# A change to a kernel

A Trainium2 kernel in raw Bass. Each change is traced through the code before it is run; then its result is given, and at the end why.

## The inputs

From the reference program:

~~~python
kernel_name = 'mk_macaron_d2_jaxref_r8_6e0142'
~~~

The reference program's inputs, by name, type and shape:

~~~text
L0_attn_x: float32 [8, 256, 128]
L0_attn_ln_gamma: float32 [128]
L0_attn_ln_beta: float32 [128]
L0_attn_w_qkv: float32 [128, 3072]
L0_attn_w_out: float32 [1024, 128]
L0_attn_b_out: float32 [128]
L0_ffn_ew: float32 [6, 3]
L0_ffn_act_w: float32 [6]
L0_ffn_We: float32 [20, 128, 128]
L0_ffn_be: float32 [20, 128]
L0_ffn_Wq: float32 [6, 128, 128]
L0_ffn_Wk: float32 [6, 128, 128]
L0_ffn_Wv: float32 [6, 128, 128]
L0_ffn_Wo: float32 [6, 128, 128]
L0_ffn_ln_g: float32 [128]
L0_ffn_ln_b: float32 [128]
L1_attn_in_proj_w: float32 [512, 128]
L1_attn_conv1d_w: float32 [256, 1, 4]
L1_attn_conv1d_bias: float32 [256]
L1_attn_x_proj_w: float32 [96, 256]
L1_attn_dt_proj_w: float32 [256, 64]
L1_attn_dt_proj_b: float32 [256]
L1_attn_A_log: float32 [256, 16]
L1_attn_D: float32 [256]
L1_attn_conv1db_w: float32 [256, 1, 4]
L1_attn_conv1db_bias: float32 [256]
L1_attn_x_projb_w: float32 [96, 256]
L1_attn_dt_projb_w: float32 [256, 64]
L1_attn_dt_projb_b: float32 [256]
L1_attn_A_b_log: float32 [256, 16]
L1_attn_D_b: float32 [256]
L1_attn_out_proj_w: float32 [128, 256]
L1_attn_fft_conv_w: float32 [512, 512, 5]
L1_attn_fft_conv_b: float32 [512]
L1_ffn_gate_w: float32 [128, 8]
L1_ffn_w1: float32 [8, 128, 64]
L1_ffn_w2: float32 [8, 64, 128]
L1_ffn_w3: float32 [8, 128, 64]
~~~

## The kernel

This version passes the check below. Parts that the changes do not touch are left out, as marked.

~~~python
from contextlib import ExitStack
import numpy as np
import concourse.bass as bass
from concourse import mybir
F32 = mybir.dt.float32
ALU = mybir.AluOpType
ACT = mybir.ActivationFunctionType
AX = mybir.AxisListType
P = 128
D = 128
B, N = 8, 256
TOK = B * N
TT = TOK // P
NODES = 6
HEADS, DH = 8, 16
SLOT = 32
GROUP = P // SLOT
NG = HEADS // GROUP
# ... lines 19 to 21 left out
def node_sources(c):
    nsrc = min(c + 1, 5)
    first = c - nsrc
    edge = sum(min(i + 1, 5) for i in range(c))
    return (c, first + 1, first + nsrc // 2 + 1), (edge + nsrc - 1, edge, edge + nsrc // 2)
class Kernel:
    def __init__(self, nc, d, ctx):
        self.nc, self.d, self.ctx, self.sems = nc, d, ctx, {}
        self.x = self.sb("x", [P, TT, D])
        self.xT = self.sb("xT", [P, TOK])
        self.ident = self.sb("ident", [P, P])
        self.eps = self.sb("eps", [P, 1])
        self.eps6 = self.sb("eps6", [P, 1])
    def sb(self, name, shape, ctx=None, dt=F32):
        return (ctx or self.ctx).enter_context(self.nc.sbuf_tensor(f"sb_{name}", shape, dt))
    def psum(self, name, shape, ctx, dt=F32):
        return ctx.enter_context(self.nc.psum_tensor(f"ps_{name}", shape, dt))
# ... lines 39 to 42 left out
        if id(ctx) not in self.sems:
# ... lines 44 to 47 left out
def load_phase(k, gb):
    nc = k.nc
    with ExitStack() as ctx:
        loaded = k.sem("loaded", ctx)
# ... lines 52 to 62 left out
def norm_phase(k, tag, times=1, affine=None):
    nc = k.nc
    with ExitStack() as ctx:
# ... lines 66 to 70 left out
        tp = k.psum(f"{tag}_tp", [P, 4, 512], ctx)
# ... lines 72 to 122 left out
class FfnWeights:
    def __init__(self, k, ctx):
        self.wq = k.sb("ffn_wq", [P, NODES, D], ctx)
        self.wk = k.sb("ffn_wk", [P, NODES, D], ctx)
        self.wv = k.sb("ffn_wv", [P, NODES, D], ctx)
        self.we = k.sb("ffn_we", [P, NODES, D], ctx)
        self.wo = k.sb("ffn_wo", [P, NODES, D], ctx)
        self.bq = k.sb("ffn_bq", [P, NODES], ctx)
        self.bk = k.sb("ffn_bk", [P, NODES], ctx)
        self.bo = k.sb("ffn_bo", [P, NODES], ctx)
        self.identb = k.sb("ffn_identb", [P, P], ctx, BF16)
        self.hot = k.sb("ffn_hot", [P, HEADS], ctx)
def ffn_prepare(k, w):
    nc, d = k.nc, k.d
    with ExitStack() as ctx:
# ... lines 138 to 140 left out
        wv = k.sb("prep_wv", [P, NODES, D], ctx)
        wo = k.sb("prep_wo", [P, NODES, D], ctx)
# ... lines 143 to 151 left out
        loaded = k.sem("prep_loaded", ctx)
# ... lines 153 to 204 left out
class Item:
    def __init__(self, c, b, parity):
        self.c, self.b, self.parity = c, b, parity
        self.n = b + B * c
# ... lines 209 to 214 left out
        for back in range(STAGES):
# ... lines 216 to 224 left out
    for late in range(1, STAGES):
        step(*[None] * late, *[Item(NODES - 1, B - 1 - i, (1 + i) % 2) for i in range(STAGES - late)])
def ffn_phase(k, w, tag):
    nc, d = k.nc, k.d
    with ExitStack() as ctx:
# ... lines 230 to 232 left out
        stack = k.sb(f"{tag}_stack", [P, 2, 2, HEADS, N], ctx, BF16)
# ... lines 234 to 236 left out
        mx = k.sb(f"{tag}_mx", [P, 2, HEADS], ctx)
        mr = k.sb(f"{tag}_mr", [P, 2, HEADS], ctx)
        mp = k.sb(f"{tag}_mp", [P, 2, 3, HEADS], ctx, BF16)
        pt = k.sb(f"{tag}_pt", [P, 2, NG, 2, GROUP, N], ctx)
        cs = k.sb(f"{tag}_cs", [P, NG, N], ctx)
        rsum = k.sb(f"{tag}_rsum", [P, NG, 2, GROUP], ctx)
# ... lines 243 to 262 left out
            def step(f, a, m, t):
                if not f:
                    return
                out = scr[f.parity]
                here = 16 * (f.n + 1)
                sp.wait_ge(s["p3_sb"], here)
                sp.dma_start(out.rearrange("t p n -> p t n"), parts[:, f.parity, :, :]).then_inc(s["scr_in"], 16)
                for g in range(NG):
                    if f.later(2):
                        sp.wait_ge(s["st_ps"], 4 * f.n - 6 + 2 * g)
                    if g == 0:
                        sp.wait_ge(s["scr_in"], here)
                    row = 0
                    for n in RUNS:
                        src = bass.AP(out.tensor, g * GROUP * N,
                                      [[HEADS * N, n * DH], [(6 - n) * P * N, 2], [N, GROUP], [1, N]])
                        sp.dma_start(stack[row:row + n * DH, f.parity, :, g * GROUP:(g + 1) * GROUP, :], src)\
                            .then_inc(s[f"stack{g}"], 16)
                        row += n * DH
            ffn_schedule(sp, step)
        @block.tensor
        def _(pe):
            def scores(a, j):
                g, half, pair = j // 4, j // 2 % 2, j % 2
                if j % 4 == 0:
                    pe.wait_ge(s[f"stack{g}"], 16 * len(RUNS) * (a.n + 1))
                if a.later(1) or j >= 2:
                    pe.wait_ge(s["mx_sb"], a.n * 8 + (j - 1))
                if a.later(1) and j == 0:
                    pe.wait_ge(s["mc_sb"], a.n)
                for h in range(2):
                    last = nc.tensor.matmul(s_bank[j % 2][:, h, :],
                                            stack[0:ROWS, a.parity, 0, g * GROUP + pair * 2 + h, half * P:(half + 1) * P],
                                            stack[0:ROWS, a.parity, 1, g * GROUP + pair * 2 + h, :], start=True, stop=True)
                last.then_inc(s["s_ps"], 1)
            def scores_t(m, i):
                g, half = divmod(i, 2)
# ... lines 300 to 305 left out
            def context(t, g):
                pe.wait_ge(s["pt_sb"], t.n * 4 + 2 * g + 2)
                for half in range(2):
                    for h in range(GROUP):
                        last = nc.tensor.matmul(act_bank[h * SLOT:(h + 1) * SLOT, g * N:(g + 1) * N],
                                                v[:, t.parity, half, g * GROUP + h, :],
                                                pt[:, t.parity, g, half, h, :], start=half == 0, stop=half == 1,
                                                tile_position=(0, h * SLOT))
                last.then_inc(s["ctx_ps"], 1)
# ... lines 315 to 332 left out
            def step(f, a, m, t):
# ... lines 334 to 354 left out
                if t:
                    if m:
                        pe.wait_ge(s["v_sb"], m.n + 1)
# ... lines 358 to 395 left out
        def _(dve):
# ... lines 397 to 404 left out
            def step(f, a, m, t):
                if m:
                    dve.wait_ge(s["mx_sb"], m.n * 8 + 8)
                    nc.vector.tensor_scalar(mp[:, :, 0, :], mx[:, :, :], -1.0, None, ALU.mult).then_inc(s["m1_sb"], 1)
# ... lines 409 to 414 left out
                    nc.vector.tensor_tensor(mp[:, :, 2, :], mr[:, :, :], mp[:, :, 1, :], ALU.subtract).then_inc(s["mp_sb"], 1)
                if f:
                    first_rest(f)
                if m:
                    dve.wait_ge(s["mc_sb"], m.n + 1)
                    nc.vector.tensor_copy(stack[ROWS:ROWS + MAXROWS, m.parity, 0, :, :],
                                          mrow[ROWS:ROWS + MAXROWS, :].rearrange("p (o n) -> p o n", o=1)
                                          .broadcast_to([MAXROWS, HEADS, N])).then_inc(s["m_sb"], 1)
# ... lines 423 to 425 left out
                if t:
                    dve.wait_ge(s["ct_ps"], t.n + 1)
                    ct = mix_bank[:, :].rearrange("p (g a h e) -> p g a h e", g=NG, a=2, h=GROUP)
                    nc.vector.reciprocal(rsum[:, :, :, :], ct[:, :, :, :, SUMROW]).then_inc(s["rsum_sb"], 1)
# ... lines 430 to 436 left out
                for j in range(8):
                    if a:
                        g, half, pair = j // 4, j // 2 % 2, j % 2
                        dve.wait_ge(s["s_ps"], a.n * 8 + j + 1)
                        head = g * GROUP + pair * 2
                        nc.vector.tensor_reduce(mx[:, half, head:head + 2], s_bank[j % 2][:, :, :], AX.X, ALU.max)\
                            .then_inc(s["mx_sb"], 1)
                    if t and j == 5:
                        dve.wait_ge(s["out_ps"], t.n + 1)
                        nc.vector.tensor_scalar(slice_of(nodes[t.c + 1], t), mix_bank[:, 0:N], w.bo[:, t.c:t.c + 1], None,
                                                ALU.add).then_inc(s["node_sb"], 1)
            nc.vector.memset(stack[ROWS:P, :, :, :, :], 0.0).then_inc(s["rows_set"], 1)
# ... lines 449 to 455 left out
        def _(pool):
            def step(f, a, m, t):
                if m:
                    if m.later(2):
                        pool.wait_ge(s["v_ps"], m.n - 1)
                    wait_inputs(pool, m)
                    nc.gpsimd.tensor_copy(vsrc[:, m.parity, :], slice_of(nodes[node_sources(m.c)[0][2]], m))\
                        .then_inc(s["vsrc_sb"], 1)
                if f:
                    pool.wait_ge(s["p2_sb"], f.n + 1)
                    nc.gpsimd.tensor_tensor(parts[:, f.parity, 2:4, :], r1[:, :, :], parts[:, f.parity, 1:5:3, :], ALU.subtract)\
                        .then_inc(s["p3_sb"], 16)
# ... lines 468 to 472 left out
        def _(act):
            def step(f, a, m, t):
                if m:
                    act.wait_ge(s["v_ps"], m.n + 1)
                    nc.scalar.activation(v[:, m.parity, :, :, 0:DH],
                                         act_bank[:, 0:N].rearrange("p (a h e) -> p a h e", a=2, h=HEADS),
                                         ACT.Copy).then_inc(s["v_sb"], 1)
                if f:
# ... lines 481 to 483 left out
                    for i, bias in enumerate((w.bq, w.bk)):
                        last = nc.scalar.activation(parts[:, f.parity, 5 * i, :], mix_bank[:, i * N:(i + 1) * N], ACT.Identity,
                                                    bias=bias[:, f.c:f.c + 1])
# ... lines 487 to 498 left out
                for i in range(4):
                    if m:
                        g, half = divmod(i, 2)
                        act.wait_ge(s["st_ps"], m.n * 4 + i + 1)
                        nc.scalar.activation(pt[:, m.parity, g, half, :, :], t_bank[i % 2][:, :, :], ACT.Exp)\
                            .then_inc(s["pt_sb"], 1)
                    if t and i == 1:
                        act.wait_ge(s["cb_ps"], t.n + 1)
                        nc.scalar.activation(cf[:, :], act_bank[:, 0:N], ACT.Copy).then_inc(s["cf_sb"], 1)
# ... lines 508 to 511 left out
def ffn_end(k, tag, node, banks):
    nc = k.nc
    with ExitStack() as ctx:
# ... lines 515 to 520 left out
        loaded = k.sem(f"{tag}_gb_loaded", ctx)
# ... lines 522 to 527 left out
        def _(sp):
            sp.dma_start(gb[:, :, :], k.d["ln_gb"].partition_broadcast(P)).then_inc(loaded, 16)
# ... lines 530 to 539 left out
        def _(act):
            for g in range(TT // 4):
                act.wait_ge(tok_ps, g + 1)
                flat = banks[g // 2][:, :, :].rearrange("p a n -> p (a n)")
                nc.scalar.activation(y[:, 4 * g:4 * g + 4, :].rearrange("p t d -> p (t d)"),
                                     flat[:, (g % 2) * 512:(g % 2 + 1) * 512], ACT.Copy).then_inc(tok_sb, 1)
            act.wait_ge(step_done, 2 * TT)
            nc.scalar.activation(sd[:, :], mv[:, :, 1], ACT.Sqrt, bias=k.eps6[:, :]).then_inc(sd_done, 1)
        @block.vector
        def _(dve):
# ... lines 550 to 558 left out
                nc.vector.bn_aggr(mv[:, t, :], stats[:, t, :]).then_inc(step_done, 1)
            dve.wait_ge(loaded, 16)
            chained(nc.vector.tensor_scalar(gb[:, :, :], gb[:, :, :], 0.5, None, ALU.mult), 2 * TT + 1)
            chained(nc.vector.tensor_tensor(y[:, :, :], y[:, :, :], mv[:, :, 0:1].broadcast_to([P, TT, D]), ALU.subtract),
                    2 * TT + 2)
            dve.wait_ge(sd_done, 1)
            chained(nc.vector.reciprocal(rs[:, :], sd[:, :]), 2 * TT + 3)
            chained(nc.vector.tensor_tensor(y[:, :, :], y[:, :, :],
                                            rs[:, :].rearrange("p (t o) -> p t o", o=1).broadcast_to([P, TT, D]), ALU.mult),
                    2 * TT + 4)
            chained(nc.vector.tensor_tensor(y[:, :, :], y[:, :, :], gb[:, 0:1, :].broadcast_to([P, TT, D]), ALU.mult),
                    2 * TT + 5)
            chained(nc.vector.tensor_tensor(y[:, :, :], y[:, :, :], gb[:, 1:2, :].broadcast_to([P, TT, D]), ALU.add),
# ... lines 572 to 629 stand in the diff
                sp.dma_start(t[tuple([slice(None)] * len(t.shape))], d[n]).then_inc(s["loaded"], 16)
# ... lines 631 to 777 stand in the diff
    EH = EXPERTS * HID
    CH = EH // P
    with ExitStack() as ctx:
        wg = k.sb(f"{tag}_wg", [P, EXPERTS], ctx)
        w1 = k.sb(f"{tag}_w1", [P, EH], ctx)
        w3 = k.sb(f"{tag}_w3", [P, EH], ctx)
        w2 = k.sb(f"{tag}_w2", [P, CH, D], ctx)
        lg = k.sb(f"{tag}_lg", [P, TT, EXPERTS], ctx)
        mx = k.sb(f"{tag}_mx", [P, TT], ctx)
        tot = k.sb(f"{tag}_tot", [P, TT], ctx)
        best = k.sb(f"{tag}_best", [P, TT, 8], ctx)
        rest = k.sb(f"{tag}_rest", [P, TT, EXPERTS], ctx)
        gate = k.sb(f"{tag}_gate", [P, TT, EXPERTS], ctx)
        xb = k.sb(f"{tag}_xb", [P, 2, P], ctx)
# ... lines 792 to 795 left out
        a1 = [k.psum(f"{tag}_a1{i}", [P, EH], ctx) for i in range(2)]
        a3 = [k.psum(f"{tag}_a3{i}", [P, EH], ctx) for i in range(2)]
        tp = [k.psum(f"{tag}_tp{i}", [P, CH, P], ctx) for i in range(2)]
# ... lines 799 to 813 left out
        def _(sp):
            for t, n in loads:
                sp.dma_start(t[tuple([slice(None)] * len(t.shape))], d[n]).then_inc(s["loaded"], 16)
        @block.tensor
        def _(pe):
            pe.wait_ge(s["loaded"], 16 * len(loads))
# ... lines 820 to 823 left out
            def up(t, p):
                pe.wait_ge(s["xb_sb"], t + 1)
# ... lines 826 to 828 left out
                nc.tensor.matmul(a3[p][:, :], xb[:, p, :], w3[:, :], start=True, stop=True).then_inc(s["a_ps"], 1)
            def turn(t, p):
                pe.wait_ge(s["h_sb"], t + 1)
                for c in range(CH):
                    last = nc.tensor.transpose(tp[p][:, c, :], h[:, p, c * P:(c + 1) * P], k.ident[:, :])
                last.then_inc(s["tp_ps"], 1)
            def down(t, p):
                pe.wait_ge(s["hT_sb"], t + 1)
                if later(t, 1):
                    pe.wait_ge(s["x_sb"], t - 1)
# ... lines 839 to 841 left out
            def two(pair):
# ... lines 843 to 858 left out
        def _(pool):
            def fetch(t, p):
                if later(t, 1):
                    pool.wait_ge(s["a_ps"], t - 1)
                nc.gpsimd.tensor_copy(xb[:, p, :], k.xT[:, bass.ds(t * P, P)] if not isinstance(t, int)
                                      else k.xT[:, t * P:(t + 1) * P]).then_inc(s["xb_sb"], 1)
            def multiply(t, p):
                pool.wait_ge(s["g_sb"], t + 1)
                if later(t, 1):
                    pool.wait_ge(s["tp_ps"], t - 1)
                nc.gpsimd.tensor_tensor(h[:, p, :], u1[:, p, :], u3[:, p, :], ALU.mult).then_inc(s["h_sb"], 1)
            def two(pair):
# ... lines 871 to 882 left out
        def _(act):
            act.wait_ge(s["chain"], 2)
            nc.scalar.activation(lg[:, :, :], lg[:, :, :], ACT.Exp).then_inc(s["exp_sb"], 1)
            def step(t, p):
                act.wait_ge(s["u_sb"], t + 1)
                nc.scalar.activation(u1[:, p, :], u1[:, p, :], ACT.Silu).then_inc(s["g_sb"], 1)
                act.wait_ge(s["tp_ps"], t + 1)
                nc.scalar.activation(hT[:, p, :, :], tp[p][:, :, :], ACT.Copy).then_inc(s["hT_sb"], 1)
            schedule(act, step)
        @block.vector
        def _(dve):
# ... lines 894 to 916 left out
            def finish(t, p):
                dve.wait_ge(s["y_ps"], t + 1)
                xs = k.x[:, bass.ds(t, 1), :] if not isinstance(t, int) else k.x[:, t:t + 1, :]
                yv = yp[p][:, 0:D].rearrange("p (o d) -> p o d", o=1)
                nc.vector.scalar_tensor_tensor(xs, yv, 0.5, xs, ALU.mult, ALU.add).then_inc(s["x_sb"], 1)
            def scale(t, p):
# ... lines 923 to 931 left out
            def two(pair):
# ... lines 933 to 950 left out
class Seq:
    def __init__(self, b, parity):
        self.b, self.parity = b, parity
# ... lines 954 to 963 left out
def mamba_phase(k):
    nc, d = k.nc, k.d
    with ExitStack() as ctx:
# ... lines 967 to 982 left out
        xb = k.sb("mb_xb", [P, 2, N], ctx)
# ... lines 984 to 1039 left out
        def _(pe):
            def project(f, slot):
# ... lines 1042 to 1073 left out
            def frequency(m, slot):
                seen = m.b * FREQ
                def turn(n, bank, fn):
                    since(pe, "f_sb", seen + max(n - 1, 0))
                    fn(f_bank[bank]).then_inc(s["f_ps"], 1)
# ... lines 1079 to 1156 left out
            def project_out(o, f, m):
                pe.wait_ge(s["yt_sb"], o.b + 1)
                if f:
                    pe.wait_ge(s["sz_sb"], f.b + 1)
                elif m:
                    pe.wait_ge(s["u_sb"], 2 * m.b + 2)
                else:
                    pe.wait_ge(s["x_sb"], o.b)
                for half in range(2):
                    for c in range(DC):
                        last = nc.tensor.matmul(w_bank[:, 0, half * P:(half + 1) * P], yf[:, c, half * P:(half + 1) * P],
                                                wop[:, c, :], start=c == 0, stop=c == DC - 1)
                last.then_inc(s["o_ps"], 1)
            def step(f, m, o):
                for slot in range(8):
                    if m:
                        spread(m, slot)
                        frequency(m, slot)
                    if o and slot == 0:
                        total(o, UNITS - 1)
                    if m and slot:
                        total(m, slot - 1)
                    if f:
                        project(f, slot)
                    if o and slot == OUT_SLOT:
                        project_out(o, f, m)
# ... lines 1183 to 1187 left out
        def _(act):
# ... lines 1189 to 1223 left out
            def decay(m, un, chunks=range(DC)):
# ... lines 1225 to 1228 left out
                for c in chunks:
                    for i in range(SG):
                        n = g * SG + i
                        last = nc.scalar.activation(da[:, un % 2, c, i, 1:N], dl[:, m.parity, r, c, 1:N], ACT.Exp,
                                                    scale=an[:, r, c, n:n + 1])
# ... lines 1234 to 1267 left out
            def step(f, m, o):
# ... lines 1269 to 1275 left out
                for slot in range(8):
# ... lines 1277 to 1282 left out
                    if o and slot == 1:
                        act.wait_ge(s["mv_sb"], DC * (o.b + 1))
                        nc.scalar.activation(sd[:, :], mv[:, :, 1], ACT.Sqrt, bias=k.eps[:, :]).then_inc(s["sd_sb"], 1)
# ... lines 1286 to 1289 left out
            act.wait_ge(s["loaded"], 16 * len(loads))
            nc.scalar.activation(an[:, :, :, :], an[:, :, :, :], ACT.Exp).then_inc(s["an_exp"], 1)
            act.wait_ge(s["consts"], 1)
            act.wait_ge(s["zeroed"], 3)
            mamba_schedule(act, step)
        @block.vector
        def _(dve):
            def front(f, slot):
# ... lines 1298 to 1314 left out
                elif slot in (3, 5):
# ... lines 1316 to 1320 left out
                    nc.vector.tensor_tensor(bcr[:, :], w_bank[:, 0, :], bc[:, f.parity, r, :], ALU.subtract).then_inc(s["bcr_sb"], 1)
# ... lines 1322 to 1370 left out
            def energy(o):
                dve.wait_ge(s["f_sb"], FREQ * (o.b + 1))
                nc.vector.tensor_tensor(vv[:, :, :], sq[:, :, 0:N], sq[:, :, N:2 * N], ALU.add).then_inc(s["sq2_sb"], 1)
            def gather(o):
                n = o.b + 1
                nc.vector.tensor_reduce(zo[:, :], sz[:, o.parity, :, :], AX.X, ALU.max).then_inc(s["zmax"], 1)
                dve.wait_ge(s["zmax"], 2 * n - 1)
                nc.vector.tensor_scalar(nzo[:, :], zo[:, :], -1.0, None, ALU.mult).then_inc(s["zmax"], 1)
# ... lines 1379 to 1381 left out
                dve.wait_ge(s["v_sb"], n)
# ... lines 1383 to 1390 left out
                nc.vector.tensor_tensor(yf[:, :, :], yf[:, :, :], yr[:, :, ::-1], ALU.add).then_inc(s["ysum_sb"], 1)
                dve.wait_ge(s["ysum_sb"], n)
                dve.wait_ge(s["st_sb"], DC * n)
                nc.vector.tensor_tensor(yf[:, :, :], yf[:, :, :], sz[:, o.parity, :, :], ALU.mult).then_inc(s["ym_sb"], 1)
                for c in range(DC):
                    nc.vector.bn_aggr(mv[:, c, :], st[:, c, :]).then_inc(s["mv_sb"], 1)
            def combine(o):
                n = o.b + 1
                dve.wait_ge(s["sd_sb"], n)
                nc.vector.reciprocal(rs[:, :], sd[:, :]).then_inc(s["rs_sb"], 1)
# ... lines 1401 to 1407 left out
                nc.vector.tensor_tensor(yf[:, :, :], yf[:, :, :], vv[:, :, :], ALU.add).then_inc(s["yt_sb"], 1)
            def add_output(o):
                dve.wait_ge(s["o_ps"], o.b + 1)
                xs = k.x[:, bass.ds(o.b * 2, 2), :] if not isinstance(o.b, int) else k.x[:, 2 * o.b:2 * o.b + 2, :]
                nc.vector.tensor_tensor(xs, xs, w_bank[:, 0, :].rearrange("p (t e) -> p t e", t=2), ALU.add)\
                    .then_inc(s["x_sb"], 1)
            def step(f, m, o):
                if o:
                    energy(o)
                for slot in range(8):
                    if m:
                        scan(m, slot)
                        if slot == SU:
                            collect(m, 0)
                    if o:
                        if slot == 0:
                            gather(o)
                        elif slot == 1:
                            combine(o)
                        elif slot == OUT_SLOT:
                            add_output(o)
                    if f:
                        front(f, slot)
            nc.vector.memset(da[:, :, :, :, 0:1], 0.0).then_inc(s["zeroed"], 1)
            nc.vector.memset(xp[:, :, :, 0:TAPS - 1], 0.0).then_inc(s["zeroed"], 1)
            nc.vector.memset(fc[:, :, :], 0.0).then_inc(s["zeroed"], 1)
            dve.wait_ge(s["an_exp"], 1)
            nc.vector.tensor_scalar(an[:, :, :, :], an[:, :, :, :], -1.0, None, ALU.mult).then_inc(s["consts"], 1)
# ... lines 1436 to 1439 left out
        def _(pool):
            def step(f, m, o):
                if f:
                    if positive(f.b - 1):
                        pool.wait_ge(s["z_ps"], f.b - 1)
                        pool.wait_ge(s["f_ps"], (f.b - 2) * FREQ + 1)
                    xs = k.xT[:, bass.ds(f.b * N, N)] if not isinstance(f.b, int) else k.xT[:, f.b * N:(f.b + 1) * N]
                    nc.gpsimd.tensor_copy(xb[:, f.parity, :], xs).then_inc(s["xb_sb"], 1)
                if m:
                    for un in range(UNITS):
                        n = m.b * UNITS + un + 1
                        hb = h[:, un % 2, :, :, :]
                        pool.wait_ge(s["hc_sb"], n)
                        nc.gpsimd.tensor_tensor(hb[:, :, 0:2, :], hb[:, :, 0:2, :], hb[:, :, 2:4, :], ALU.add)\
                            .then_inc(s["half_sb"], 1)
                        pool.wait_ge(s["half_sb"], n)
                        nc.gpsimd.tensor_tensor(hb[:, :, 0, :], hb[:, :, 0, :], hb[:, :, 1, :], ALU.add).then_inc(s["hs_sb"], 1)
# ... lines 1457 to 1467 left out
def program(nc, d, phases=PHASES):
    with ExitStack() as ctx:
# ... lines 1470 to 1474 left out
        for n, phase in enumerate(phases):
# ... lines 1476 to 1484 left out
            elif phase == "attn":
                attn_phase(k)
            elif phase.startswith("moe"):
                moe_phase(k, f"m{n}")
            else:
                mamba_phase(k)
        store_phase(k)
        weights.close()
def layout(i):
    f = np.float32
    a = {n: np.asarray(v) for n, v in i.items()}
    x = a["L0_attn_x"].reshape(TT, P, D).transpose(1, 0, 2)
    edges = np.array([node_sources(c)[1] for c in range(NODES)])
    we = a["L0_ffn_We"][edges]
# ... lines 1499 to 1510 stand in the diff
    inverse = np.concatenate([np.concatenate([cos2, sin2], 1), np.concatenate([-sin2, cos2], 1)]) / N
    m = {n: a["L1_attn_" + n] for n in ("conv1d_w", "conv1db_w", "conv1d_bias", "conv1db_bias", "x_proj_w", "x_projb_w", "dt_proj_w",
                                        "dt_projb_w", "dt_proj_b", "dt_projb_b", "A_log", "A_b_log", "D", "D_b", "fft_conv_w")}
    def both(forward, backward):
        v = np.stack([m[forward], m[backward]])
        return v.reshape(2, DC, P, *v.shape[2:]).transpose(2, 0, 1, *range(3, v.ndim + 1))
    xpw = np.zeros((P, 2, DC, 2, P), f)
    for r, n in enumerate(("x_proj_w", "x_projb_w")):
        wt = m[n].T.reshape(DC, P, DT_RANK + 2 * STATE).transpose(1, 0, 2)
        for i in range(3):
            xpw[:, r, :, 0, i * 2 * STATE:(i + 1) * 2 * STATE] = wt[:, :, DT_RANK:]
        xpw[:, r, :, 1, :DT_RANK] = wt[:, :, :DT_RANK]
    dtw = np.zeros((P, 2, CH_I), f)
    dtw[:DT_RANK] = np.stack([m["dt_proj_w"].T, m["dt_projb_w"].T], 1)
    w13 = {n: a[f"L1_ffn_{n}"].transpose(1, 0, 2).reshape(D, EXPERTS * HID) for n in ("w1", "w3")}
    return {
        "x": x,
        "ident": np.eye(P, dtype=f),
        "weT": we.transpose(3, 1, 0, 2),
        "weq": we[:, 0].transpose(1, 0, 2),
        "wq": by_dim(a["L0_ffn_Wq"]),
        "wk": by_dim(a["L0_ffn_Wk"]),
        "wv": a["L0_ffn_Wv"].transpose(1, 0, 2),
        "wo": a["L0_ffn_Wo"].transpose(1, 0, 2),
        "be": a["L0_ffn_be"][edges].transpose(2, 1, 0),
        "ew": np.broadcast_to(a["L0_ffn_ew"].T, (P, 3, NODES)),
# ... lines 1537 to 1545 stand in the diff
        "cvw": both("conv1d_w", "conv1db_w")[:, :, :, 0],
        "cvb": both("conv1d_bias", "conv1db_bias"),
        "xpw": xpw,
        "dtw": dtw,
        "dtb": both("dt_proj_b", "dt_projb_b"),
        "alog": both("A_log", "A_b_log"),
        "dp": both("D", "D_b"),
        "wop": rows(a["L1_attn_out_proj_w"].T),
        "pick": ((slot % (2 * STATE) == np.arange(2 * STATE)) & (slot < 6 * STATE)).astype(f),
        "fa": rows(np.concatenate([cos2, -sin2], 1)).astype(f),
        "gm": rows(np.concatenate([cos2, -sin2, sin2], 1)).reshape(P, DC, 3, CH_I).astype(f),
        "gi": rows(inverse).astype(f),
        "cw": m["fft_conv_w"].transpose(1, 2, 0).reshape(XC_CH, P, FREQ_TAPS, 2 * CH_I).transpose(1, 0, 2, 3),
        "cb": a["L1_attn_fft_conv_b"].reshape(XC_CH, P).T,
# ... lines 1560 to 1562 left out
        "w2": a["L1_ffn_w2"].reshape(EXPERTS * HID // P, P, D).transpose(1, 0, 2),
        "ln_gb": np.stack([a["L0_ffn_ln_g"], a["L0_ffn_ln_b"]]),
# ... lines 1565 to 1577 left out
~~~

## The check

Each version is built for the chip and then run in the instruction-level simulator with its race detector on. The run must end, and the outputs must be finite and agree with the reference within bounds. A version can fail by a data race, a semaphore race, a deadlock, NaN or inf, wrong values, a read of memory that it has not written, or a refusal by the build. The simulator fills memory that was never written with NaN and refuses most reads of bytes that still belong to an earlier tile. The race detector takes semaphore waits and drains, with what follows from them, as order. Queue order serves between TensorE's matmuls and transposes, except in the row-tile case below; on another engine it does not order a compute instruction's write after an earlier compute instruction's read, whatever the distance. It also counts as data races, when nothing orders them, two engines on one PSUM bank and 32-partition quadrant, reads included; two matmuls from different row tiles of one tiling mode into one bank and quadrant; and two Pool instructions in which different Q7 cores both read or both write the same 16 partitions, the cores being counted from each operand's start partition. A wait on an engine's compute instruction covers its earlier compute instructions. Most reads of SBUF or PSUM bytes last written under another tensor's name are refused, padding included.

## Change 1, to the kernel above

~~~diff
--- before.py
+++ after.py
@@ -572,58 +572,47 @@
                     2 * TT + 6)
             nc.vector.tensor_tensor(k.x[:, :, :], k.x[:, :, :], y[:, :, :], ALU.add)
 HA, DA = 16, 64
-PAIRS = HA // 2
+QUADS = HA // 4
+HALF = DA // 2
+UNITS_A = B * QUADS
+SOFT_LAG, TURN_LAG, PROJ_LAG = 2, 3, 4
 VBUFS = 4
 class Unit:
-    def __init__(self, b, p):
-        self.b, self.p, self.n = b, p, b * PAIRS + p
-def attn_schedule(engine, step):
-    def units(b, p, first=False):
-        out = []
-        for back in range(4):
-            if p >= back:
-                out.append(Unit(b, p - back))
-            else:
-                out.append(None if first else Unit(b - 1, p - back + PAIRS))
-        return out
-    for p in range(PAIRS):
-        step(*units(0, p, first=True))
-    with engine.Fori(1, B) as b:
-        for p in range(PAIRS):
-            step(*units(b, p))
-    for late in range(1, 4):
-        step(*([None] * late + [Unit(B - 1, PAIRS - 1 - i) for i in range(4 - late)]))
+    def __init__(self, n):
+        self.n = n
+        self.b, self.p = divmod(n, QUADS)
+        self.two = n % 2
+def attn_unit(step, lag):
+    return Unit(step - lag) if 0 <= step - lag < UNITS_A else None
 def attn_phase(k):
     nc, d = k.nc, k.d
     with ExitStack() as ctx:
-        wqk = k.sb("at_wqk", [P, 4, HA * DA], ctx)
+        wqk = k.sb("at_wqk", [P, 4, QUADS, P], ctx)
         wv = k.sb("at_wv", [P, HA * DA], ctx)
-        wo = k.sb("at_wo", [P, PAIRS, D], ctx)
+        wo = k.sb("at_wo", [P, HA // 2, D], ctx)
         rope = k.sb("at_rope", [P, 2, N], ctx)
         bo = k.sb("at_bo", [P, D], ctx)
-        xb = k.sb("at_xb", [P, N], ctx)
-        rot = k.sb("at_rot", [P, 2, 2, N], ctx)
-        q = k.sb("at_q", [P, 2, N], ctx)
-        km = k.sb("at_km", [P, 2, 2, N], ctx)
-        v = k.sb("at_v", [P, VBUFS, 2, 2, DA], ctx)
-        mx = k.sb("at_mx", [P, 2, 4], ctx)
-        nmx = k.sb("at_nmx", [P, 2, 4], ctx)
-        rsum = k.sb("at_rsum", [P, 2, 4], ctx)
-        rinv = k.sb("at_rinv", [P, 2, 4], ctx)
-        pr = k.sb("at_pr", [P, 2, 4, N], ctx)
-        pt = k.sb("at_pt", [P, 2, 2, N], ctx)
-        cx = k.sb("at_cx", [P, N], ctx)
-        plain = k.psum("at_plain", [P, 2, N], ctx)
-        swapped = k.psum("at_swapped", [P, 2, N], ctx)
-        sc = k.psum("at_sc", [P, 4, N], ctx)
-        tp = k.psum("at_tp", [P, 2, 2, N], ctx)
+        turned = k.sb("at_turned", [P, 2, 2, 2, N], ctx)
+        rot = k.sb("at_rot", [P, 2, 2, 2, N], ctx)
+        v = k.sb("at_v", [P, VBUFS, 2, 4, DA], ctx)
+        mx = k.sb("at_mx", [P, 2, 8], ctx)
+        nmx = k.sb("at_nmx", [P, 2, 8], ctx)
+        rsum = k.sb("at_rsum", [P, 2, 8], ctx)
+        rinv = k.sb("at_rinv", [P, 2, 8], ctx)
+        pr = k.sb("at_pr", [P, 2, 8, N], ctx)
+        pt = k.sb("at_pt", [P, 4, 2, N], ctx)
+        cx = k.sb("at_cx", [P, 2, 2, N], ctx)
+        sc = [k.psum(f"at_sc{h}", [P, 2, N], ctx) for h in range(4)]
+        tp = [k.psum(f"at_tp{i}", [P, 2, N], ctx) for i in range(2)]
+        proj = k.psum("at_proj", [P, 2, N], ctx)
         vc = k.psum("at_vc", [P, 2, N], ctx)
-        op = k.psum("at_op", [P, 512], ctx)
-        names = ["loaded", "zeroed", "bias", "xb_sb", "proj_ps", "v_ps", "v_sb", "rot_sb", "q_sb", "km_sb", "sc_ps", "mx_sb", "nmx_sb",
-                 "pr_sb", "rinv_sb", "pn_sb", "tp_ps", "pt_sb", "cx_ps", "cx_sb", "op_ps", "x_sb"]
+        names = ["loaded", "bias", "proj_ps", "rope_sb", "rot_sb", "v_ps", "v_sb", "sc_ps", "mx_sb", "nmx_sb",
+                 "pr_sb", "rinv_sb", "pn01_sb", "pn23_sb", "tp_ps", "pt_sb", "cx_ps", "cx_sb", "op_ps", "x_sb"]
         s = {n: k.sem(f"at_{n}", ctx) for n in names}
         block = ctx.enter_context(nc.Block())
         loads = [(wqk, "wqk"), (wv, "wv1"), (wo, "wout"), (rope, "rope")]
+        steps = range(UNITS_A + PROJ_LAG)
+        scale = float(DA) ** -0.5
         @block.sync
         def _(sp):
             for t, n in loads:
@@ -631,147 +620,212 @@
             sp.dma_start(bo[:, :], d["b_out"].partition_broadcast(P)).then_inc(s["loaded"], 16)
         @block.tensor
         def _(pe):
-            def step(f, m, t, u):
+            def project(f, which):
+                if f.n or which:
+                    pe.wait_ge(s["rope_sb"], 2 * f.n + which)
+                for half in range(2):
+                    last = nc.tensor.matmul(proj[:, half, :], wqk[:, 2 * which + half, f.p, :], k.xT[:, f.b * N:(f.b + 1) * N],
+                                            start=True, stop=True)
+                last.then_inc(s["proj_ps"], 1)
+            def values(f, o):
+                if o:
+                    pe.wait_ge(s["x_sb"], o.n + 1)
+                elif f.n:
+                    t = attn_unit(f.n, PROJ_LAG - 1)
+                    if t:
+                        pe.wait_ge(s["cx_sb"], t.n + 1)
+                    pe.wait_ge(s["v_sb"], f.n)
+                for half in range(2):
+                    last = nc.tensor.matmul(vc[:, half, :], k.xT[:, f.b * N + half * P:f.b * N + (half + 1) * P],
+                                            wv[:, f.p * N:(f.p + 1) * N], start=True, stop=True)
+                last.then_inc(s["v_ps"], 1)
+            def scores(m):
+                pe.wait_ge(s["rot_sb"], 4 * m.n + 4)
+                if m.n:
+                    pe.wait_ge(s["pr_sb"], 4 * m.n)
+                for qh in range(2):
+                    for half in range(2):
+                        for h in range(4):
+                            rows = slice(h * HALF, (h + 1) * HALF)
+                            last = nc.tensor.matmul(sc[h][:, qh, :], rot[rows, m.two, 0, half, qh * P:(qh + 1) * P],
+                                                    rot[rows, m.two, 1, half, :], start=half == 0, stop=half == 1,
+                                                    tile_position=(h * HALF, 0))
+                last.then_inc(s["sc_ps"], 1)
+            def turn(t, h):
+                pe.wait_ge(s[("pn01_sb", "pn23_sb")[h // 2]], t.n + 1)
+                if t.n or h >= 2:
+                    pe.wait_ge(s["pt_sb"], 4 * t.n + h - 1)
+                for qh in range(2):
+                    for kh in range(2):
+                        last = nc.tensor.transpose(tp[h % 2][:, kh, qh * P:(qh + 1) * P],
+                                                   pr[:, t.two, 2 * h + qh, kh * P:(kh + 1) * P], k.ident[:, :])
+                last.then_inc(s["tp_ps"], 1)
+            def context(t):
+                f = attn_unit(t.n, -TURN_LAG)
+                o = attn_unit(t.n, 1)
+                pe.wait_ge(s["pt_sb"], 4 * t.n + 4)
                 if f:
-                    if not isinstance(f.n, int) or f.n:
-                        pe.wait_ge(s["rot_sb"], f.n)
-                    xs = k.xT[:, bass.ds(f.b * N, N)] if not isinstance(f.b, int) else k.xT[:, f.b * N:(f.b + 1) * N]
-                    for i in range(4):
-                        bank = plain if i < 2 else swapped
-                        last = nc.tensor.matmul(bank[:, i % 2, :], wqk[:, i, f.p * P:(f.p + 1) * P], xs, start=True, stop=True)
-                    last.then_inc(s["proj_ps"], 1)
-                if f:
-                    pe.wait_ge(s["xb_sb"], f.b + 1)
-                    if u:
-                        pe.wait_ge(s["cx_sb"], u.n + 1)
-                    elif f.n:
-                        pe.wait_ge(s["v_sb"], f.n)
-                    for half in range(2):
-                        last = nc.tensor.matmul(vc[:, 0, half * P:(half + 1) * P], xb[:, half * P:(half + 1) * P],
-                                                wv[:, f.p * P:(f.p + 1) * P], start=True, stop=True)
-                    last.then_inc(s["v_ps"], 1)
-                if m:
-                    pe.wait_ge(s["q_sb"], m.n + 1)
-                    pe.wait_ge(s["km_sb"], m.n + 1)
-                    if not isinstance(m.n, int) or m.n:
-                        pe.wait_ge(s["pr_sb"], m.n)
-                    for h in range(2):
-                        for qh in range(2):
-                            last = nc.tensor.matmul(sc[:, 2 * h + qh, :], q[:, m.p % 2, qh * P:(qh + 1) * P],
-                                                    km[:, m.p % 2, h, :], start=True, stop=True)
-                    last.then_inc(s["sc_ps"], 1)
-                if t:
-                    pe.wait_ge(s["pn_sb"], t.n + 1)
-                    if not isinstance(t.n, int) or t.n:
-                        pe.wait_ge(s["pt_sb"], 2 * t.n)
-                    for h in range(2):
-                        for qh in range(2):
-                            for kh in range(2):
-                                last = nc.tensor.transpose(tp[:, h, kh, qh * P:(qh + 1) * P],
-                                                           pr[:, t.p % 2, 2 * h + qh, kh * P:(kh + 1) * P], k.ident[:, :])
-                        last.then_inc(s["tp_ps"], 1)
-                if u:
-                    pe.wait_ge(s["cx_sb"], u.n + 1)
-                    if u.p == 0 and (not isinstance(u.b, int) or u.b):
-                        pe.wait_ge(s["x_sb"], u.b)
-                    for half in range(2):
-                        last = nc.tensor.matmul(op[:, half * P:(half + 1) * P], cx[:, half * P:(half + 1) * P], wo[:, u.p, :],
-                                                start=u.p == 0 and half == 0, stop=u.p == PAIRS - 1, skip_group_check=True)
-                    last.then_inc(s["op_ps"], 1)
-                if t:
-                    pe.wait_ge(s["pt_sb"], 2 * t.n + 2)
-                    if f:
-                        pe.wait_ge(s["v_sb"], f.n + 1)
+                    pe.wait_ge(s["v_sb"], f.n + 1)
+                elif o:
+                    pe.wait_ge(s["x_sb"], o.n + 1)
+                for pair in range(2):
                     for kh in range(2):
                         for h in range(2):
-                            last = nc.tensor.matmul(vc[h * DA:(h + 1) * DA, 1, :], v[:, t.p % VBUFS, kh, h, :],
-                                                    pt[:, h, kh, :], start=kh == 0, stop=kh == 1, tile_position=(0, h * DA))
-                    last.then_inc(s["cx_ps"], 1)
+                            last = nc.tensor.matmul(vc[h * DA:(h + 1) * DA, pair, :], v[:, t.n % VBUFS, kh, 2 * pair + h, :],
+                                                    pt[:, 2 * pair + h, kh, :], start=kh == 0, stop=kh == 1,
+                                                    tile_position=(0, h * DA))
+                last.then_inc(s["cx_ps"], 1)
+            def project_out(o):
+                pe.wait_ge(s["cx_sb"], o.n + 1)
+                for half in range(2):
+                    for pair in range(2):
+                        last = nc.tensor.matmul(vc[:, 0, half * P:(half + 1) * P], cx[:, o.two, pair, half * P:(half + 1) * P],
+                                                wo[:, 2 * o.p + pair, :], start=pair == 0, stop=pair == 1)
+                last.then_inc(s["op_ps"], 1)
             pe.wait_ge(s["loaded"], 16 * (len(loads) + 1))
-            pe.wait_ge(s["zeroed"], 1)
-            attn_schedule(pe, step)
+            for step in steps:
+                f, m = attn_unit(step, 0), attn_unit(step, SOFT_LAG)
+                t, o = attn_unit(step, TURN_LAG), attn_unit(step, PROJ_LAG)
+                if m:
+                    scores(m)
+                if t:
+                    turn(t, 2)
+                    turn(t, 3)
+                if f:
+                    project(f, 0)
+                if o:
+                    project_out(o)
+                if f:
+                    values(f, o)
+                    project(f, 1)
+                if t:
+                    context(t)
+                if m:
+                    turn(m, 0)
+                    turn(m, 1)
         @block.vector
         def _(dve):
-            def step(f, m, t, u):
-                if t:
-                    dve.wait_ge(s["pr_sb"], t.n + 1)
-                    nc.vector.reciprocal(rinv[:, t.p % 2, :], rsum[:, t.p % 2, :]).then_inc(s["rinv_sb"], 1)
-                    dve.wait_ge(s["rinv_sb"], t.n + 1)
-                    for i in range(4):
-                        last = nc.vector.tensor_scalar(pr[:, t.p % 2, i, :], pr[:, t.p % 2, i, :], rinv[:, t.p % 2, i:i + 1],
-                                                       None, ALU.mult)
-                    last.then_inc(s["pn_sb"], 1)
-                if f:
-                    dve.wait_ge(s["proj_ps"], f.n + 1)
-                    if not isinstance(f.n, int) or f.n:
-                        dve.wait_ge(s["q_sb"], f.n)
-                        dve.wait_ge(s["km_sb"], f.n)
-                    for i, bank in enumerate((plain, swapped)):
-                        last = nc.vector.tensor_tensor(rot[:, i, :, :], bank[:, :, :],
-                                                       rope[:, i:i + 1, :].broadcast_to([P, 2, N]), ALU.mult)
-                    last.then_inc(s["rot_sb"], 1)
-                if m:
+            def rotate(f, which):
+                dve.wait_ge(s["proj_ps"], 2 * f.n + which + 1)
+                if f.n:
+                    dve.wait_ge(s["rot_sb"], 4 * f.n - 2 + 2 * which)
+                for i in range(2):
+                    last = nc.vector.tensor_tensor(turned[:, which, i, :, :], proj[:, :, :],
+                                                   rope[:, i:i + 1, :].broadcast_to([P, 2, N]), ALU.mult)
+                last.then_inc(s["rope_sb"], 1)
+            def row_max(m, pair):
+                if pair == 0:
                     dve.wait_ge(s["sc_ps"], m.n + 1)
-                    nc.vector.tensor_reduce(mx[:, m.p % 2, :], sc[:, :, :], AX.X, ALU.max).then_inc(s["mx_sb"], 1)
-                    dve.wait_ge(s["mx_sb"], m.n + 1)
-                    nc.vector.tensor_scalar(nmx[:, m.p % 2, :], mx[:, m.p % 2, :], -(float(DA) ** -0.5), None, ALU.mult)\
-                        .then_inc(s["nmx_sb"], 1)
-                if f:
-                    dve.wait_ge(s["rot_sb"], f.n + 1)
-                    if not isinstance(f.n, int) or f.n >= 2:
-                        dve.wait_ge(s["sc_ps"], f.n - 1)
-                    for h in range(2):
-                        rows = slice(h * DA, (h + 1) * DA)
-                        last = nc.vector.tensor_tensor(km[rows, f.p % 2, h, :], rot[rows, 0, 1, :], rot[rows, 1, 1, :], ALU.add)
-                    last.then_inc(s["km_sb"], 1)
-                if u and u.p == PAIRS - 1:
-                    dve.wait_ge(s["op_ps"], u.n + 1)
-                    xs = k.x[:, bass.ds(u.b * 2, 2), :] if not isinstance(u.b, int) else k.x[:, 2 * u.b:2 * u.b + 2, :]
-                    nc.vector.tensor_tensor(xs, xs, op[:, 0:N].rearrange("p (t d) -> p t d", t=2), ALU.add)\
-                        .then_inc(s["x_sb"], 1)
-            nc.vector.memset(km[:, :, :, :], 0.0).then_inc(s["zeroed"], 1)
+                for h in (2 * pair, 2 * pair + 1):
+                    last = nc.vector.tensor_reduce(mx[:, m.two, 2 * h:2 * h + 2], sc[h][:, :, :], AX.X, ALU.max)
+                last.then_inc(s["mx_sb"], 1)
+                dve.wait_ge(s["mx_sb"], 2 * m.n + pair + 1)
+                nc.vector.tensor_scalar(nmx[:, m.two, 4 * pair:4 * pair + 4], mx[:, m.two, 4 * pair:4 * pair + 4], -scale,
+                                        None, ALU.mult).then_inc(s["nmx_sb"], 1)
+            def invert(m, pair):
+                dve.wait_ge(s["pr_sb"], 4 * m.n + 2 * pair + 2)
+                nc.vector.reciprocal(rinv[:, m.two, 4 * pair:4 * pair + 4], rsum[:, m.two, 4 * pair:4 * pair + 4])\
+                    .then_inc(s["rinv_sb"], 1)
+            def normalize(m):
+                dve.wait_ge(s["rinv_sb"], 2 * m.n + 1)
+                for i in range(4):
+                    last = nc.vector.tensor_scalar(pr[:, m.two, i, :], pr[:, m.two, i, :], rinv[:, m.two, i:i + 1],
+                                                   None, ALU.mult)
+                last.then_inc(s["pn01_sb"], 1)
+            def add(o):
+                dve.wait_ge(s["op_ps"], o.n + 1)
+                if o.n:
+                    dve.wait_ge(s["x_sb"], o.n)
+                xs = k.x[:, 2 * o.b:2 * o.b + 2, :]
+                nc.vector.tensor_tensor(xs, xs, vc[:, 0, :].rearrange("p (t d) -> p t d", t=2), ALU.add)\
+                    .then_inc(s["x_sb"], 1)
             dve.wait_ge(s["loaded"], 16 * (len(loads) + 1))
             nc.vector.tensor_tensor(k.x[:, :, :], k.x[:, :, :],
                                     bo[:, :].rearrange("p (o d) -> p o d", o=1).broadcast_to([P, TT, D]), ALU.add)\
                 .then_inc(s["bias"], 1)
             dve.wait_ge(s["bias"], 1)
-            attn_schedule(dve, step)
+            for step in steps:
+                f, m, o = attn_unit(step, 0), attn_unit(step, SOFT_LAG), attn_unit(step, PROJ_LAG)
+                if m:
+                    row_max(m, 0)
+                if f:
+                    rotate(f, 0)
+                if o:
+                    add(o)
+                if m:
+                    row_max(m, 1)
+                    invert(m, 0)
+                    normalize(m)
+                if f:
+                    rotate(f, 1)
+                if m:
+                    invert(m, 1)
         @block.gpsimd
         def _(pool):
-            def step(f, m, t, u):
+            def rotate(f, which):
+                pool.wait_ge(s["rope_sb"], 2 * f.n + which + 1)
+                if f.n >= 2:
+                    pool.wait_ge(s["sc_ps"], f.n - 1)
+                nc.gpsimd.tensor_tensor(rot[:, f.two, which, 0, :], turned[:, which, 0, 0, :], turned[:, which, 1, 1, :],
+                                        ALU.subtract).then_inc(s["rot_sb"], 1)
+                nc.gpsimd.tensor_tensor(rot[:, f.two, which, 1, :], turned[:, which, 0, 1, :], turned[:, which, 1, 0, :],
+                                        ALU.add).then_inc(s["rot_sb"], 1)
+            def normalize(m):
+                pool.wait_ge(s["rinv_sb"], 2 * m.n + 2)
+                for i in range(4, 8):
+                    last = nc.gpsimd.tensor_scalar(pr[:, m.two, i, :], pr[:, m.two, i, :], rinv[:, m.two, i:i + 1],
+                                                   None, ALU.mult)
+                last.then_inc(s["pn23_sb"], 1)
+            for step in steps:
+                f, m = attn_unit(step, 0), attn_unit(step, SOFT_LAG)
                 if f:
-                    if f.p == 0:
-                        if not isinstance(f.b, int) or f.b:
-                            pool.wait_ge(s["v_ps"], f.n)
-                        xs = k.xT[:, bass.ds(f.b * N, N)] if not isinstance(f.b, int) else k.xT[:, f.b * N:(f.b + 1) * N]
-                        nc.gpsimd.tensor_copy(xb[:, :], xs).then_inc(s["xb_sb"], 1)
-                    pool.wait_ge(s["rot_sb"], f.n + 1)
-                    if not isinstance(f.n, int) or f.n >= 2:
-                        pool.wait_ge(s["sc_ps"], f.n - 1)
-                    nc.gpsimd.tensor_tensor(q[:, f.p % 2, :], rot[:, 0, 0, :], rot[:, 1, 0, :], ALU.add).then_inc(s["q_sb"], 1)
-            pool.wait_ge(s["zeroed"], 1)
-            attn_schedule(pool, step)
+                    rotate(f, 0)
+                    rotate(f, 1)
+                if m:
+                    normalize(m)
         @block.scalar
         def _(act):
-            def step(f, m, t, u):
+            def evacuate(t, h):
+                act.wait_ge(s["tp_ps"], 4 * t.n + h + 1)
+                if t.n and h == 0:
+                    act.wait_ge(s["cx_ps"], t.n)
+                nc.scalar.activation(pt[:, h, :, :], tp[h % 2][:, :, :], ACT.Copy).then_inc(s["pt_sb"], 1)
+            def context(o):
+                act.wait_ge(s["cx_ps"], o.n + 1)
+                if o.n >= 2:
+                    act.wait_ge(s["op_ps"], o.n - 1)
+                nc.scalar.activation(cx[:, o.two, :, :], vc[:, :, :], ACT.Copy).then_inc(s["cx_sb"], 1)
+            def exponent(m, h):
+                act.wait_ge(s["nmx_sb"], 2 * m.n + h // 2 + 1)
+                if m.n >= 2 and h == 0:
+                    act.wait_ge(s["tp_ps"], 4 * (m.n - 1))
+                for i in (2 * h, 2 * h + 1):
+                    last = nc.scalar.activation(pr[:, m.two, i, :], sc[h][:, i % 2, :], ACT.Exp, scale=scale,
+                                                bias=nmx[:, m.two, i:i + 1], accum_out=rsum[:, m.two, i:i + 1])
+                last.then_inc(s["pr_sb"], 1)
+            for step in steps:
+                f, m = attn_unit(step, 0), attn_unit(step, SOFT_LAG)
+                t, o = attn_unit(step, TURN_LAG), attn_unit(step, PROJ_LAG)
+                if t:
+                    evacuate(t, 0)
+                    evacuate(t, 1)
+                if o:
+                    context(o)
+                if t:
+                    evacuate(t, 2)
+                    evacuate(t, 3)
+                if m:
+                    exponent(m, 0)
+                    exponent(m, 1)
                 if f:
                     act.wait_ge(s["v_ps"], f.n + 1)
-                    nc.scalar.activation(v[:, f.p % VBUFS, :, :, :],
-                                         vc[:, 0, :].rearrange("p (a h e) -> p a h e", a=2, h=2), ACT.Copy).then_inc(s["v_sb"], 1)
-                if t:
-                    for h in range(2):
-                        act.wait_ge(s["tp_ps"], 2 * t.n + h + 1)
-                        nc.scalar.activation(pt[:, h, :, :], tp[:, h, :, :], ACT.Copy).then_inc(s["pt_sb"], 1)
-                if m:
-                    act.wait_ge(s["nmx_sb"], m.n + 1)
-                    for i in range(4):
-                        last = nc.scalar.activation(pr[:, m.p % 2, i, :], sc[:, i, :], ACT.Exp, scale=float(DA) ** -0.5,
-                                                    bias=nmx[:, m.p % 2, i:i + 1], accum_out=rsum[:, m.p % 2, i:i + 1])
-                    last.then_inc(s["pr_sb"], 1)
-                if t:
-                    act.wait_ge(s["cx_ps"], t.n + 1)
-                    nc.scalar.activation(cx[:, :], vc[:, 1, :], ACT.Copy).then_inc(s["cx_sb"], 1)
-            attn_schedule(act, step)
+                    if f.n >= VBUFS:
+                        act.wait_ge(s["cx_ps"], f.n - VBUFS + 1)
+                    nc.scalar.activation(v[:, f.n % VBUFS, :, :, :],
+                                         vc[:, :, :].rearrange("p a (h e) -> p a h e", h=4), ACT.Copy).then_inc(s["v_sb"], 1)
+                if m:
+                    exponent(m, 2)
+                    exponent(m, 3)
 EXPERTS, HID = 8, 64
 def moe_phase(k, tag):
     nc, d = k.nc, k.d
@@ -1499,12 +1553,9 @@
     def by_dim(w):
         return w.reshape(NODES, D, HEADS, DH).transpose(1, 0, 3, 2).reshape(D, NODES, D)
     slot = np.arange(P)[:, None]
-    wqkv = a["L0_attn_w_qkv"].reshape(D, 3, HA, 2, DA // 2)
-    qk = wqkv[:, :2]
-    half = DA // 2
+    wqkv = a["L0_attn_w_qkv"].reshape(D, 3, QUADS, 4, 2, HALF)
     angle = np.arange(N)[:, None] / 10000.0 ** (np.arange(0, DA, 2) / DA)[None, :]
-    sin, cos = np.sin(angle).T, np.cos(angle).T
-    rope = np.stack([np.tile(cos, (4, 1)), np.tile(np.concatenate([-sin, sin]), (2, 1))], 1).astype(f)
+    rope = np.stack([np.tile(np.cos(angle).T, (4, 1)), np.tile(np.sin(angle).T, (4, 1))], 1).astype(f)
     cos2 = np.cos(2 * np.pi * (np.outer(np.arange(N), np.arange(N)) % N) / N)
     sin2 = np.sin(2 * np.pi * (np.outer(np.arange(N), np.arange(N)) % N) / N)
     rows = lambda m: m.reshape(-1, P, m.shape[1]).transpose(1, 0, 2)
@@ -1537,9 +1588,9 @@
         "aw": np.broadcast_to(a["L0_ffn_act_w"], (P, NODES)),
         "hot": ((slot >= ROWS) & (slot < ROWS + MAXROWS) & ((slot - ROWS) % HEADS == np.arange(HEADS))).astype(f),
         "at_gb": np.stack([a["L0_attn_ln_gamma"], a["L0_attn_ln_beta"]], 1),
-        "wqk": np.concatenate([qk, qk[:, :, :, ::-1]], 1).reshape(D, 4, HA * DA),
+        "wqk": wqkv[:, :2].transpose(0, 1, 4, 2, 3, 5).reshape(D, 4, QUADS, P),
         "wv1": wqkv[:, 2].reshape(D, HA * DA),
-        "wout": a["L0_attn_w_out"].reshape(PAIRS, P, D).transpose(1, 0, 2),
+        "wout": a["L0_attn_w_out"].reshape(HA // 2, P, D).transpose(1, 0, 2),
         "b_out": a["L0_attn_b_out"],
         "rope": rope,
         "win": a["L1_attn_in_proj_w"].T,
~~~

### Trace

1. Hunks in diff order.
 - Constants and schedule: `PAIRS` and `attn_schedule` (a `Fori`) go; `QUADS` = 4, `HALF` = 32, `UNITS_A` = 32 and lags 2, 3, 4 come in, with `attn_unit(step, lag)`.
 - Allocations: new SBUF `turned`, `rot`, `v`, `pr`, `pt`, `cx`; PSUM `sc[0..3]`, `tp[0..1]`, `proj`, `vc`; semaphores gain `rope_sb`, `pn01_sb`, `pn23_sb` and lose `zeroed`, `xb_sb`, `q_sb`, `km_sb`, `pn_sb`.
 - TensorE: `project`, `values`, `scores` (row tiles of 32), `turn`, `context`, `project_out`.
 - VectorE: `rotate`, `row_max`, `invert`, `normalize`, `add`. GpSimd: `rotate`, `normalize`. ScalarE: `evacuate`, `context`, `exponent`, and the copy into `v`.
 - `layout`: `wqk` in halves by quad, `rope` as cos and sin, `wout` by `HA // 2`.

2. PSUM size. Each `[P, 2, N]` fp32 tensor is 2*256*4 = 2048 bytes, one bank. 4 + 2 + 1 + 1 = 8 banks, exactly the eight of the Trainium skill's PSUM page. It fits. In SBUF, `wqk` and `pr` are 16 KiB each per partition and the phase comes to roughly 80 KiB, far from the limit.

3. Layout. `wqkv[:, :2]` is (D, 2, 4, 4, 2, 32); transposed (0,1,4,2,3,5) it is (D, q/k, half, quad, head, 32), so index `2 * which + half` picks one half of four heads. Rows h*32.. of `proj` belong to head h. `rot[..,0]` = x1*cos - x2*sin and `rot[..,1]` = x2*cos + x1*sin, which equals the old plain-plus-swapped form. Values agree.

4. Scores. Do row tiles share a bank? `sc[h][:, qh, :]` with `tile_position=(h * HALF, 0)` gives each row tile its own bank. Within a bank, qh = 0 runs half 0 (start) and half 1 before qh = 1 starts, so clearing the bits of the bank loses no open group. `if m.n: pe.wait_ge(s["pr_sb"], 4 * m.n)` waits for the four exponents of unit m-1, and those follow the row maxima through `nmx_sb`. Closed.

5. Rotation chain. `project(f, which)` waits `rope_sb` >= 2f+which, the previous `rotate` out of `proj`. DVE rewrites `turned[which]` at `rot_sb` >= 4f-2+2*which, which is the pool's pair of increments for the same `which` of unit f-1. Pool rewrites `rot[two]` at `sc_ps` >= f-1, after scores(f-2). Closed.

6. Softmax buffers. `exponent(m, 0)` waits `tp_ps` >= 4*(m-1), all turns through unit m-2, before overwriting `pr[two]`. `tp_ps` order: turns 0 and 1 of unit n come at step n+2, turns 2 and 3 at step n+3 ahead of unit n+1's, so the count is 4n+h+1. `rinv` is rewritten after `pr_sb` of unit m, which by that same wait follows both normalizations of unit m-2. `nmx_sb` at 2m+h//2+1 orders DVE's read of `sc[h]` before ScalarE's, so the two do not meet in one bank. Closed.

7. The shared bank `vc` has four users: `values`, `context(t)`, `project_out(o)` and their readers. TensorE order within a step: scores, turns 2 and 3, project 0, project_out, values, project 1, context, turns 0 and 1. Early trips of `values`:
 - step 0: f = 0, o = None; no wait, `v_ps` = 1.
 - step 1: f = 1, o = None; `attn_unit(1, 3)` is None, so only `v_sb` >= 1.
 - step 2: f = 2; `attn_unit(2, 3)` is None, so `v_sb` >= 2.
 - step 3: f = 3; o = `attn_unit(3, 4)` is None as 3 - 4 < 0. The `elif f.n:` branch runs, and `t = attn_unit(f.n, PROJ_LAG - 1)` = `attn_unit(3, 3)` = Unit(0), an object and therefore true. It executes `pe.wait_ge(s["cx_sb"], t.n + 1)`, that is `cx_sb` >= 1.

8. Who can raise `cx_sb` to 1 by then? The only increment is ScalarE's `context(o)`: `nc.scalar.activation(cx[:, o.two, :, :], ...).then_inc(s["cx_sb"], 1)`. Its first o is Unit(0), at step 4, after `act.wait_ge(s["cx_ps"], o.n + 1)`, `cx_ps` >= 1. The only increment of `cx_ps` is TensorE's `context(t)`, whose first t is Unit(0) at TensorE step 3, and in that step `values(f, o)` stands before `context(t)`. TensorE therefore waits for a result of a matmul that it issues later on its own queue.

9. Can ScalarE move on by another way? At its step 3 it does `evacuate(0, 0..3)`, fed by turns that TensorE has issued, then `exponent(1, 0)` and `exponent(1, 1)`, then for f = 3 `act.wait_ge(s["v_ps"], 4)`. The fourth `v_ps` increment is the `values(3)` that is stuck. So ScalarE stops even before step 4. Does TensorE reach the wait at all? Step 3 first needs `rot_sb` >= 8 and `pr_sb` >= 4 for scores(1): `pr_sb` = 4 comes from exponents of unit 0 at ScalarE step 2, after `v_ps` >= 3, which step 2's `values` gives. Then `turn(0, 2)` needs `pn23_sb` >= 1 from Pool's step 2, and `pt_sb` >= 1 from ScalarE's step 3. `project(3, 0)` needs `rope_sb` >= 6, from step 2. All arrive. The cycle is reached on every schedule.

10. Does something fail earlier, in steps 0 to 3? `vc` at steps 1 and 2 is rewritten only after `v_sb`, its reader. `pt` is first written at step 3, `cx` not yet. `v[:, 0..2]` are distinct slots. `rot[0]` is rewritten for f = 2 after `sc_ps` >= 1, given by scores(0) at the start of TensorE step 2; Pool only stalls briefly. `turned` is written by both rope products before `rope_sb` fires. GpSimd's operands are all in SBUF and start at partition 0. No race precedes the stop.

11. Remaining places, briefly. For s >= 4, `values` takes `x_sb` >= o+1, given by `add(o)` after `project_out(o)`; `context` in steps 32 to 34 takes the `elif o:` wait; `cx[two]` reuse waits `op_ps` >= o-1; `v` slot reuse waits `cx_ps` >= f-3. These close. The `else` case at f = 3 alone is a cycle.

12. Weighing: no operand found illegal, no race and no wrong index. One certain fault stands: at step 3 TensorE waits for `cx_sb` >= 1, which depends on its own later `context(0)`. The forecast is that the version stops for ever in the attention phase.

Verdict before the run: it deadlocks (chance of passing: 2 in 100).

### Result

The version deadlocked.

~~~text
DeadlockException: Deadlock detected!
simulate(): machine quiescent with 14 timeline(s) still parked — deadlock:
  Core 0: PE waits for ACT, ACT waits for PE.
  The program has branches, so an instruction said to be still to come may never run.
  Core 0: PE is stuck at I-8615 (EventSemaphore, just before kernel.py:639): at_cx_sb (Sem117) is 0 and must be >= 1. ACT I-12029 (Activation, kernel.py:797) would add 1, but comes 8 instructions after I-12016, where ACT is stuck; 31 more instructions would add to it.
  Core 0: ACT is stuck at I-12016 (Activation, kernel.py:824): at_v_ps (Sem105) is 3 and must be >= 4. PE I-8617 (Matmult, kernel.py:639) would add 1, but comes 2 instructions after I-8615, where PE is stuck; 28 more instructions would add to it.
  Core 0: PL is stuck at I-11599 (EventSemaphore, just before kernel.py:769): at_rope_sb (Sem103) is 7 and must be >= 8. DVE I-10705 (TensorTensor, kernel.py:713) would add 1, but comes 2 instructions after I-10703, where DVE is stuck; 56 more instructions would add to it.
  Core 0: DVE is stuck at I-10703 (EventSemaphore, just before kernel.py:713): at_proj_ps (Sem102) 
~~~

## Trying a fix

Steps 7 to 9 already found this cycle: the message's PE, held by `at_cx_sb` at 0 for 1, stands ahead of `context(0)`, and ACT is held by `at_v_ps` at 3 for 4. A repair can drop the `cx_sb` wait from `values` while keeping `v_sb`.

~~~diff
--- before.py
+++ after.py
@@ -632,7 +632,4 @@
                     pe.wait_ge(s["x_sb"], o.n + 1)
                 elif f.n:
-                    t = attn_unit(f.n, PROJ_LAG - 1)
-                    if t:
-                        pe.wait_ge(s["cx_sb"], t.n + 1)
                     pe.wait_ge(s["v_sb"], f.n)
                 for half in range(2):
~~~

The branch serves only f = 1, 2 and 3, before any `context` has written `vc`. The last user is then `values(f - 1)`, whose reader `v_sb` >= f covers. From f = 4 on, `x_sb` closes the bank. ScalarE gets its fourth `v_ps`, `context(0)` gets `v_sb` >= 4 and `cx_sb` follows at step 4. Steps 4 to 35 never ran, so a hidden cycle or race there is the main risk; a recount of their waits found none. Chance of passing: 88 in 100.

The patched version passed the check.

The pass confirms that no second deadlock or race shows in the simulator once the three lines are gone; the patched version was not run on a chip. The patch cures the fault. Those lines acted only at f = 3, so it gives up no order that any buffer needs and keeps the whole change: the quad units, the lags, the shared bank `vc`. The code shows no other place to mend.

## Why change 1 failed

A queue cannot pass a wait whose increment depends on its own later instruction; this follows from the code and the message. Before the change, `values` waited on `cx_sb` only for `u`, three units back, whose context matmuls came at lag 2, one step earlier. `TURN_LAG` = 3 moved them behind the wait. A chip would hang too (not run); the Trainium skill's page on debugging hangs names unsatisfiable semaphore waits as a cause.

The trace in hindsight. Steps 7 to 9 decided it and hold. Step 2 is false in "`wqk` and `pr` are 16 KiB each per partition": `wqk` is 4\*4\*128\*4 = 8192 bytes, 8 KiB; only `pr` is 16 KiB. Its "roughly 80 KiB" should be about 70.75 KiB for the phase's own SBUF tensors. Neither affects the outcome. The pass of the patched version supports the closures in steps 4 to 6 and 11 and the layout in step 3, for the simulator. The trace named no second fault, and none showed.

To carry over. When a software pipeline has lags, run the fill trips by hand: for each wait, fallback branches included, find the increments that bring the semaphore to the awaited count and check that none of them depends on an instruction that stands behind the wait on its own queue.
